# A change to a kernel

A Trainium2 kernel in raw Bass. Each change is traced through the code before it is run; then its result is given, and at the end why.

## The inputs

The reference program's inputs, by name, type and shape:

~~~text
x: float32 [2, 2048, 512]
cond_2048: float32 [2, 1024]
mask_BxS_ik0: int32 [2, 2048]
L0_cond_norm_scale: float32 [512]
L0_cond_norm_bias: float32 [512]
L0_cond_Wq: float32 [512, 512]
L0_cond_bq: float32 [512]
L0_cond_Wk: float32 [512, 512]
L0_cond_bk: float32 [512]
L0_cond_Wv: float32 [512, 512]
L0_cond_bv: float32 [512]
L0_cond_film_emb_W: float32 [1024, 1024]
L0_cond_film_emb_b: float32 [1024]
L0_cond_film_norm_scale: float32 [512]
L0_cond_film_norm_bias: float32 [512]
L0_cond_film_out_W: float32 [512, 512]
L0_cond_film_out_b: float32 [512]
~~~

## The kernel

This version passes the check below. Parts that the changes do not touch are left out, as marked.

~~~python
import concourse.bass as bass
from concourse import mybir
from contextlib import ExitStack
F32 = mybir.dt.float32
F32R = mybir.dt.float32r
I32 = mybir.dt.int32
ALU = mybir.AluOpType
ACT = mybir.ActivationFunctionType
AX = mybir.AxisListType
P = 128
HEADS = 16
LN_EPS = 1e-5
NEG = -3.0e38
MAX_FLOOR = -1.0e38
def cond_block(nc, x, emb, mask, ns, nb, wq, bq, wk, bk, wv, bv, wf, bf, fs, fb, wo, bo, out):
    B, SEQ, D = x.shape
    E = emb.shape[1]
    TILES = SEQ // P
    C = D // P
    DH = D // HEADS
    HB = P // DH
    EC = E // P
    YC = DH + 1
    GW = HB * YC
    BANK = 512
    x_t = x.rearrange("b (p i) d -> b i p d", i=TILES)
    out_t = out.rearrange("b (p i) d -> b i p d", i=TILES)
    wf_t = wf.rearrange("(p c) n -> c p n", c=EC)
    with ExitStack() as ctx:
        def sb(name, shape, dt=F32):
            return ctx.enter_context(nc.sbuf_tensor(name, shape, dt))
        def sem(name):
            return ctx.enter_context(nc.semaphore(name))
        PS = ctx.enter_context(nc.psum_tensor("PS", [P, 8, BANK], F32))
        Wh = {w: sb(f"W{w}_high", [P, C, D], F32R) for w in "kqvo"}
        Wl = {w: sb(f"W{w}_low", [P, C, D], F32R) for w in "kqvo"}
        z32 = sb("z32", [P, TILES, D])
        k32 = sb("k32", [P, TILES, D])
        eq = sb("eq", [P, TILES, D])
        xs = sb("xs", [P, 2, D])
        zT_h = sb("zT_high", [P, 2, C, P], F32R)
        zT_l = sb("zT_low", [P, 2, C, P], F32R)
        ek_h = sb("ek_high", [P, 2, D], F32R)
        ek_l = sb("ek_low", [P, 2, D], F32R)
        z_h = sb("z_high", [P, 2, D], F32R)
        z_l = sb("z_low", [P, 2, D], F32R)
# ... lines 47 to 62 stand in the diff
        VROWS = len(VECS) * C + C
        vec_c = sb("vec_c", [P, VROWS])
        ns_c, nb_c, bv_c, fs_c, fb_c = (vec_c[:, n * C:(n + 1) * C] for n in range(5))
        bf_c = vec_c[:, 5 * C:VROWS]
        cv_c = sb("cv_c", [P, C])
        emb_wide = sb("emb_zero", [P, EC, 1, B])
        mask_i = sb("mask_i", [P, B, TILES], I32)
        mneg = sb("mask_neg", [P, B, TILES])
        emb_s = sb("emb_s", [P, B, EC])
        emb_g = sb("emb_g", [P, EC, B])
        emb_hl = sb("emb_high_low", [P, EC, 4, B], F32R)
        emb_now = sb("emb_now", [P, 2, 4 * B], F32R)
# ... lines 75 to 91 stand in the diff
        yn = z32[:, 4:6, :]
        s32 = z32[:, 6:8, :]
        xb = z32[:, 8:10, :]
# ... lines 95 to 98 left out
        x_in = [sem("x_in_0"), sem("x_in_1")]
        w_in = {w: [sem(f"w{w}_in_{c}") for c in range(C if w in "kq" else 1)] for w in "kqvo"}
        bkq_in, vec_in, emb_in, mask_in, bo_in = (sem(n) for n in ("bkq_in", "vec_in", "emb_in", "mask_in", "bo_in"))
        wf_in = [sem("wf_in_0"), sem("wf_in_1")]
        wf_high, wf_low, emb_s1, embT_ready, film_mm, film_out = (
            sem(n) for n in ("wf_high", "wf_low", "emb_split", "emb_now_s", "film_mm", "film_out"))
        wv_scaled, wv_low = sem("wv_scaled"), sem("wv_low")
# ... lines 106 to 119 stand in the diff
        g_blk, den_done, rden_ready, gn_ready, gt_done, gth_ready, gtl_ready, at_done, r32_s, rh_s, r_ready = (
            sem(n) for n in ("g_blk", "den_done", "rden_ready", "gn_ready", "gt_done", "gth_ready", "gtl_ready",
                             "at_done", "r32_s", "rh_s", "r_ready"))
        te_done, eTh_ready, eTl_ready, y_done, rq_s, y_evac, mv2_ready, ve2_s, rstd2_ready, yn_ready = (
            sem(n) for n in ("te_done", "eTh_ready", "eTl_ready", "y_done", "rq_s", "y_evac", "mv2_ready",
                             "ve2_s", "rstd2_ready", "yn_ready"))
        ts_done, silu_ready, sh_ready, sl_ready, o_done, xb_ready, o_ready = (
            sem(n) for n in ("ts_done", "silu_ready", "sh_ready", "sl_ready", "o_done", "xb_ready", "o_ready"))
        def need(eng, s, value):
            if not isinstance(value, int) or value > 0:
                eng.wait_ge(s, value)
        def pipeline(eng, first, last, lo, hi, stages, extra={}):
            def step(s):
                if extra.get(s):
                    extra[s]()
                for offset, fn in stages:
                    if 0 <= s + offset < TILES:
                        fn(s + offset, (s + offset) % 2)
            for s in range(first, lo):
                step(s)
            with eng.Fori(lo // 2, hi // 2) as pair:
                for u in range(2):
                    for offset, fn in stages:
                        fn(pair * 2 + (u + offset), (u + offset) % 2)
# ... lines 144 to 149 stand in the diff
            def load_x(b, i, u):
                sp.dma_start(xs[:, u, :], x_t[b, i]).then_inc(x_in[u], 16)
            def load_w(w, src):
                src = src.rearrange("(c p) n -> p c n", p=P)
                if w in "kq":
                    for c in range(C):
                        sp.dma_start(w_raw[w][:, c, :], src[:, c, :]).then_inc(w_in[w][c], 16)
# ... lines 157 to 175 stand in the diff
                if b == 0:
                    for c in range(EC):
# ... lines 178 to 182 left out
                        else:
                            sp.wait_ge(wf_low, c - 1)
                        sp.dma_start(z32[:, u, :], wf_t[c][:, 0:D]).then_inc(wf_in[u], 16)
# ... lines 186 to 193 stand in the diff
                def reload(i, u):
                    sp.wait_ge(xb_ready, n0 + i - 1)
                    load_x(b, i, u)
# ... lines 197 to 202 left out
                        store(pair * 2 + u, u)
# ... lines 204 to 210 stand in the diff
                sp.wait_ge(out_st[u], 16 * B * TILES // 2)
        @block.gpsimd
        def _(pool):
# ... lines 214 to 226 left out
            g.affine_select(out=same_head[:, :, :], in_=same_head[:, :, :], compare_op=ALU.is_ge, fill=0.0,
                            base=DH - 1, pattern=[[DH, HB], [0, DH]], channel_multiplier=-1).then_inc(head_s, 1)
            def w_low_parts(w, high):
                for c in range(C):
# ... lines 231 to 253 stand in the diff
                                    ALU.subtract).then_inc(zl_ready, 1)
                def sum_ek(i, u):
                    pool.wait_ge(ek_ready, n0 + i + 1)
# ... lines 257 to 262 stand in the diff
                z_low(1, 1)
                sum_ek(1, 1)
                with pool.Fori(1, TILES // 2) as pair:
# ... lines 266 to 268 left out
                def rstd_y(i, u):
                    pool.wait_ge(mv2_ready, n0 + i + 1)
                    g.tensor_tensor(mv[:, u, 1:2], mv[:, u, 1:2], eps_c[:, :], ALU.add).then_inc(ve2_s, 1)
                    pool.wait_ge(ve2_s, n0 + i + 1)
                    g.tensor_tensor(rstd[:, u:u + 1], mv[:, u, 1:2], half_pow[:, :], ALU.pow).then_inc(rstd2_ready, 1)
                def s_low(i, u):
                    pool.wait_ge(sh_ready, n0 + i + 1)
                    g.tensor_tensor(ek_l[:, u, :], s32[:, u, :], ek_h[:, u, :].bitcast(F32),
                                    ALU.subtract).then_inc(sl_ready, 1)
# ... lines 278 to 288 stand in the diff
            for n, vec in enumerate(VECS):
                rows = vec.shape[0] // P
                act.dma_start(vec_rows[n * C:n * C + rows, :], vec.rearrange("(c p) -> c p", p=P)).then_inc(vec_in, 16)
            act.dma_start(emb_s[:, :, :], emb.rearrange("b (p c) -> p b c", c=EC)).then_inc(emb_in, 16)
            act.dma_start(bkq_b["k"], bk.partition_broadcast(P)).then_inc(bkq_in, 16)
# ... lines 294 to 306 stand in the diff
                for c in range(C):
                    if w in "kq":
                        act.wait_ge(w_in[w][c], 16)
                        a.activation(Wh[w][:, c, :], w_raw[w][:, c, :], ACT.Copy,
                                     scale=ns_c[:, c:c + 1]).then_inc(w_high, 1)
                    else:
                        if w == "v":
                            act.wait_ge(wv_scaled, c + 1)
# ... lines 315 to 320 stand in the diff
                    act.wait_ge(t_done, n0 + i + 1)
                    need(act, q_done, n0 + i - 1)
                    a.activation(zT_h[:, u, :, :], PS[:, 4 + u, :].rearrange("p (c t) -> p c t", c=C),
                                 ACT.Copy).then_inc(zTh_ready, 1)
# ... lines 325 to 331 left out
                def eT_keep(i, u):
                    if isinstance(i, int):
                        act.wait_ge(te_done, n0 + i + 1)
                    a.activation(eq[:, i, :], PS[:, 6 + u, :], ACT.Copy).then_inc(te_kept, 1)
# ... lines 336 to 354 stand in the diff
                    z_keep(3, 1)
                def p1_step(i, u):
                    if not isinstance(i, int):
                        act.wait_ge(te_done, n0 + i - 1)
                    zT_high(i + 1, 1 - u)
                    exp_q(i - 1, 1 - u)
# ... lines 361 to 366 stand in the diff
                    if b == 0 and i == 4:
                        high_parts("o")
# ... lines 369 to 416 left out
                if b == 0:
                    act.wait_ge(film_mm, EC)
# ... lines 419 to 424 stand in the diff
                    act.wait_ge(o_ready, n0)
# ... lines 426 to 442 left out
                for j in range(C):
# ... lines 444 to 464 stand in the diff
                        act.wait_ge(film_ready, 2)
                    need(act, sl_ready, n0 + i - 1)
                    for c in range(C):
                        a.activation(s32[:, u, c * P:(c + 1) * P], PS[:, 6, c * P:(c + 1) * P], ACT.Silu,
                                     bias=filmB[:, c, b:b + 1], scale=filmA[:, c, b:b + 1]).then_inc(silu_ready, 1)
                def s_high(i, u):
# ... lines 471 to 500 stand in the diff
                    if w == "o":
                        v.tensor_tensor(Wl[w][:, c, :], w_raw[w][:, c, :], Wh[w][:, c, :].bitcast(F32),
                                        ALU.subtract).then_inc(w_low, 1)
                    else:
                        v.scalar_tensor_tensor(out=Wl[w][:, c, :], in0=w_raw[w][:, c, :], scalar=ns_c[:, c:c + 1],
                                               in1=Wh[w][:, c, :].bitcast(F32), op0=ALU.mult,
# ... lines 507 to 580 stand in the diff
                        zT_low(b, pair * 2 + (u + 1), 1 - u)
                        normalize(b, pair * 2 + (u + 2), u)
# ... lines 583 to 631 left out
                with dve.Fori(2 + (b == 0) * EC // 2, TILES // 2 - 1) as pair:
                    for u in range(2):
                        ek_split(pair * 2 + u, u)
# ... lines 635 to 640 stand in the diff
                    dve.wait_ge(gth_ready, C * b + j + 1)
                    v.tensor_tensor(z_l[:, j % 2, :], PS[:, 4 + (j + 1) % 2, :], z_h[:, j % 2, :].bitcast(F32),
# ... lines 643 to 666 left out
                if b == 0:
# ... lines 668 to 677 left out
                    v.scalar_tensor_tensor(out=filmB[:, :, :], in0=filmT_s[:, 0:C, :], scalar=1.0,
                                           in1=fb_c.unsqueeze(2).broadcast_to([P, C, B]), op0=ALU.add,
                                           op1=ALU.mult).then_inc(film_out, 1)
# ... lines 681 to 694 stand in the diff
                    v.reciprocal(rq[:, u, :].rearrange("p (k h) -> p k h", k=2), y_ps[:, :, :, DH]).then_inc(rq_s, 1)
                    dve.wait_ge(rq_s, n0 + i + 1)
                    need(dve, ts_done, n0 + i - 1)
                    v.tensor_tensor(y32[:, u, :].rearrange("p (k h e) -> p k h e", k=2, e=DH), y_ps[:, :, :, 0:DH],
                                    rq[:, u, :].rearrange("p (k h) -> p k h", k=2).unsqueeze(3)
                                    .broadcast_to([P, 2, HEADS // 2, DH]), ALU.mult).then_inc(y_evac, 1)
                    dve.wait_ge(y_evac, n0 + i + 1)
                    v.bn_stats(bst[:, u, :], y32[:, u, :])
                    dve.drain()
                    v.bn_aggr(mv[:, u, :], bst[:, u, :]).then_inc(mv2_ready, 1)
                def y_norm(i, u):
                    dve.wait_ge(rstd2_ready, n0 + i + 1)
                    v.tensor_scalar(yn[:, u, :], y32[:, u, :], mv[:, u, 0:1], rstd[:, u:u + 1], ALU.subtract,
                                    ALU.mult).then_inc(yn_ready, 1)
                def result(i, u):
                    dve.wait_ge(o_done, n0 + i + 1)
                    dve.wait_ge(xb_ready, n0 + i + 1)
# ... lines 712 to 719 stand in the diff
                nc.tensor.matmul(out_ps, lh, rh, start=start, stop=False)
                nc.tensor.matmul(out_ps, lh, rl, start=False, stop=False)
                return nc.tensor.matmul(out_ps, ll, rh, start=False, stop=stop)
            def transposes(bank, src):
# ... lines 724 to 739 stand in the diff
            transpose_z(0, 0, 0)
            for b in range(B):
                n0 = b * TILES
                def project_k(i, u):
                    pe.wait_ge(zTl_ready, n0 + i + 1)
                    need(pe, k_evac, n0 + i - 1)
                    for c in range(C):
                        last = three(PS[:, u, :], zT_h[:, u, c, :], zT_l[:, u, c, :], Wh["k"][:, c, :],
                                     Wl["k"][:, c, :], c == 0, c == C - 1)
# ... lines 749 to 759 stand in the diff
                    pe.wait_ge(eq_ready, n0 + i + 1)
# ... lines 761 to 768 stand in the diff
                            pe.wait_ge(zTl_ready, 1)
# ... lines 770 to 794 stand in the diff
                    project_q(1, 1)
                    pe.wait_ge(o_ready, n0)
                    pe.wait_ge(silu_ready, C * n0)
                def p1_step(i, u):
                    transpose_z(b, i + 1, 1 - u)
                    transpose_e(i - 2, u)
# ... lines 801 to 806 stand in the diff
                        p1_step(pair * 2 + u, u)
# ... lines 808 to 820 left out
                def gram(i, u, first=False, final=False):
                    pe.wait_ge(ekl_ready, n0 + i + 1)
                    pe.wait_ge(zl_ready, n0 + i + 1)
# ... lines 824 to 830 stand in the diff
                            last.then_inc(g_blk, 1)
                        if final and j == 1:
                            sum_rows()
                    last.then_inc(g_done, 1)
                def sum_rows():
# ... lines 836 to 842 stand in the diff
                    pe.wait_ge(wf_low, c + 1)
# ... lines 844 to 919 left out
                def project_out(i, u):
# ... lines 921 to 924 left out
                    for c in range(C):
                        cols = slice(c * P, (c + 1) * P)
# ... lines 927 to 934 stand in the diff
def kernel(**inputs):
# ... lines 936 to 948 left out
~~~

## The check

Each version is built for the chip and then run in the instruction-level simulator with its race detector on. The run must end, and the outputs must be finite and agree with the reference within bounds. A version can fail by a data race, a semaphore race, a deadlock, NaN or inf, wrong values, a read of memory that it has not written, or a refusal by the build. The simulator fills memory that was never written with NaN and refuses most reads of bytes that still belong to an earlier tile. The race detector takes semaphore waits and drains, with what follows from them, as order. Queue order serves between TensorE's matmuls and transposes, except in the row-tile case below; on another engine it does not order a compute instruction's write after an earlier compute instruction's read, whatever the distance. It also counts as data races, when nothing orders them, two engines on one PSUM bank and 32-partition quadrant, reads included; two matmuls from different row tiles of one tiling mode into one bank and quadrant; and two Pool instructions in which different Q7 cores both read or both write the same 16 partitions, the cores being counted from each operand's start partition. A wait on an engine's compute instruction covers its earlier compute instructions. Most reads of SBUF or PSUM bytes last written under another tensor's name are refused, padding included.

## Change 1, to the kernel above

~~~diff
--- before.py
+++ after.py
@@ -47,16 +47,15 @@
         R32 = sb("attnT32", [P, C, HB, YC])
         R_h = sb("attnT_high", [P, C, HB, YC], F32R)
         R_l = sb("attnT_low", [P, C, HB, YC], F32R)
-        cq_hl = sb("cq_high_low", [P, D], F32R)
-        spread = sb("spread", [P, P], F32R)
         colbuf = sb("colbuf", [P, D])
         ck_b = sb("ck_rows", [P, D])
+        cq_b = sb("cq_rows", [P, D])
         es = sb("exp_q", [P, D])
         M_b = PS[:, 5, :]
         bo_b = sb("bo_rows", [P, D])
         ident = sb("ident", [P, P])
         same_head = sb("same_head", [P, HB, DH])
-        ones = sb("ones", [P, 1])
+        ones = sb("ones", [P, P])
         half_pow = sb("half_pow", [P, 1])
         eps_c = sb("eps_c", [P, 1])
         VECS = (ns, nb, bv, fs, fb, bf)
@@ -75,17 +74,16 @@
         filmT_s = sb("film_cols", [P, 2 * C, B])
         filmA = sb("filmA", [P, C, B])
         filmB = sb("filmB", [P, C, B])
-        bst = sb("bn_parts", [P, 2, 6])
-        mv = sb("mean_var", [P, 2, 2])
-        rstd = sb("rstd", [P, 2])
+        bst = sb("bn_parts", [P, 4, 6])
+        mv = sb("mean_var", [P, 4, 2])
+        rstd = sb("rstd", [P, 4])
         qm = sb("q_max", [P, 2, HEADS])
         mcol = sb("k_max_col", [P, C])
         rden = sb("rden", [P, C])
         rq = sb("rq", [P, 2, HEADS])
         w_raw = {"k": k32[:, 8:12, :], "q": k32[:, 12:16, :], "v": eq[:, 8:12, :], "o": eq[:, 12:16, :]}
         bkq_b = {"k": z32[:, 8, :], "q": z32[:, 9, :]}
-        cq_b = z32[:, 10, :]
-        nbB = z32[:, 11, :].rearrange("p (c t) -> p c t", c=C)
+        nbW = {"k": z32[:, 4:8, :], "q": eq[:, 4:8, :], "v": k32[:, 4:8, :]}
         vec_rows = z32[0:VROWS, 12, 0:P]
         film = z32[0:2 * B, 12:14, :]
         y32 = z32[:, 2:4, :]
@@ -106,14 +104,16 @@
         out_st = [sem("out_st_0"), sem("out_st_1")]
         consts, pow_s, ident_s, head_s = sem("consts"), sem("pow_s"), sem("ident_s"), sem("head_s")
         w_high, w_low = sem("w_high"), sem("w_low")
-        vecT, vec_ready, nbB_s, cps_done, ckq_s, cv_s = sem("vecT"), sem("vec_ready"), sem("nb_wide_s"), sem("c_ps_done"), sem("ckq_s"), sem("cv_s")
+        vecT, vec_ready, nbW_s, nbsum_s, cps_done, ckq_s, cv_s = (
+            sem(n) for n in ("vecT", "vec_ready", "nb_times_w", "nb_sum", "c_ps_done", "ckq_s", "cv_s"))
+        next_in = [sem("next_x_in_0"), sem("next_x_in_1")]
         mneg_s, emb_ready, film_row, filmT, film_ready = (
             sem(n) for n in ("mneg_s", "emb_ready", "film_row", "filmT", "film_ready"))
         mv_ready, ve_s, rstd_ready, z_ready, z_kept, te_kept = (
             sem(n) for n in ("mv_ready", "ve_s", "rstd_ready", "z_ready", "z_kept", "te_kept"))
         t_done, zTh_ready, zTl_ready = sem("t_done"), sem("zTh_ready"), sem("zTl_ready")
-        k_done, k_evac, kmax_s, q_done, qmax_s, qsub_s, eq_ready = (
-            sem(n) for n in ("k_done", "k_evac", "kmax_s", "q_done", "qmax_s", "qsub_s", "eq_ready"))
+        k_done, k_evac, kmax_s, q_done, q_evac, qmax_s, qsub_s, eq_ready = (
+            sem(n) for n in ("k_done", "k_evac", "kmax_s", "q_done", "q_evac", "qmax_s", "qsub_s", "eq_ready"))
         mt1, mcol_s, mbig_s, mt2 = (sem(n) for n in ("mt1", "mcol_s", "mbig_s", "mt2"))
         ks_ready, ek_ready, ekh_s, ekl_ready, zh_ready, zl_ready, acc_s, g_done = (
             sem(n) for n in ("ks_ready", "ek_ready", "ekh_s", "ekl_ready", "zh_ready", "zl_ready", "acc_s", "g_done"))
@@ -144,6 +144,13 @@
             for s in range(hi, last):
                 step(s)
         P4_STEPS = (-3, TILES + 1, 4, TILES - 4)
+        LOADS = TILES - 1
+        def x_arrived(eng, b, i, u, p4):
+            eng.wait_ge(x_in[u], 16 * (b * LOADS + p4 * TILES // 2 + 1) + 8 * (i - u))
+        def z_at(b, i, u):
+            return z32[:, i, :] if b and isinstance(i, int) and i < 2 else xs[:, u, :]
+        def kept(b):
+            return b * TILES - 2 * max(b - 1, 0)
         block = ctx.enter_context(nc.Block())
         @block.sync
         def _(sp):
@@ -157,19 +164,21 @@
                 else:
                     sp.dma_start(w_raw[w], src).then_inc(w_in[w][0], 16)
             load_x(0, 0, 0)
+            load_x(0, 1, 1)
             load_w("k", wk)
-            load_x(0, 1, 1)
             load_w("q", wq)
             load_w("v", wv)
             load_w("o", wo)
             for b in range(B):
                 n0 = b * TILES
+                kept0 = kept(b) - 2 * (b > 0)
                 def load_p1(i, u):
-                    need(sp, t_done, n0 + i - 1)
-                    need(sp, z_kept, n0 + i - 1)
+                    sp.wait_ge(t_done, n0 + i - 1)
+                    sp.wait_ge(z_kept, kept0 + i - 1)
                     load_x(b, i, u)
-                for i in range(2, 4):
-                    load_p1(i, i % 2)
+                if b == 0:
+                    for i in range(2, 4):
+                        load_p1(i, i % 2)
                 with sp.Fori(2, TILES // 2) as pair:
                     for u in range(2):
                         load_p1(pair * 2 + u, u)
@@ -186,8 +195,15 @@
                         sp.dma_start(k32[:, u, :], wf_t[c][:, D:2 * D]).then_inc(wf_in[u], 16)
                 for i in range(2):
                     sp.wait_ge(t_done, n0 + TILES)
-                    sp.wait_ge(z_kept, n0 + TILES)
+                    sp.wait_ge(z_kept, kept0 + TILES)
                     load_x(b, i, i)
+                if b + 1 < B:
+                    sp.wait_ge(zh_ready, n0 + TILES)
+                    sp.wait_ge(zl_ready, n0 + TILES)
+                    if b == 0:
+                        sp.wait_ge(wf_low, EC)
+                    for i in range(2):
+                        sp.dma_start(z32[:, i, :], x_t[b + 1, i]).then_inc(next_in[i], 16)
                 def store(i, u):
                     sp.wait_ge(o_ready, n0 + i + 1)
                     sp.dma_start(out_t[b, i], ob[:, u, :]).then_inc(out_st[u], 16)
@@ -204,7 +220,7 @@
                 if b + 1 < B:
                     for i in range(2):
                         sp.wait_ge(xb_ready, n0 + TILES - 1 + i)
-                        load_x(b + 1, i, i)
+                        load_x(b + 1, 2 + i, i)
                 for i in range(TILES - 2, TILES):
                     store(i, i % 2)
             for u in range(2):
@@ -231,23 +247,46 @@
                     pool.wait_ge(w_high, high + c + 1)
                     g.tensor_tensor(Wl[w][:, c, :], w_raw[w][:, c, :], Wh[w][:, c, :].bitcast(F32),
                                     ALU.subtract).then_inc(wv_low, 1)
+            def nb_sum(n, w):
+                for c in range(1, C):
+                    pool.wait_ge(nbW_s, n * C + c + 1)
+                    if c > 1:
+                        pool.wait_ge(nbsum_s, n * (C - 1) + c - 1)
+                    g.tensor_tensor(nbW[w][:, 0, :], nbW[w][:, 0, :], nbW[w][:, c, :], ALU.add).then_inc(nbsum_s, 1)
             for b in range(B):
                 n0 = b * TILES
-                def rstd_p1(i, u):
+                def rstd_x(i, slot):
                     pool.wait_ge(mv_ready, n0 + i + 1)
-                    g.tensor_tensor(mv[:, u, 1:2], mv[:, u, 1:2], eps_c[:, :], ALU.add).then_inc(ve_s, 1)
+                    g.tensor_tensor(mv[:, slot, 1:2], mv[:, slot, 1:2], eps_c[:, :], ALU.add).then_inc(ve_s, 1)
                     pool.wait_ge(ve_s, n0 + i + 1)
-                    g.tensor_tensor(rstd[:, u:u + 1], mv[:, u, 1:2], half_pow[:, :], ALU.pow).then_inc(rstd_ready, 1)
-                for i in range(6):
-                    rstd_p1(i, i % 2)
-                if b == 0:
-                    w_low_parts("v", 2 * C)
-                    rstd_p1(6, 0)
-                    w_low_parts("o", 3 * C)
-                    rstd_p1(7, 1)
-                with pool.Fori(3 + (b == 0), TILES // 2) as pair:
+                    g.tensor_tensor(rstd[:, slot:slot + 1], mv[:, slot, 1:2], half_pow[:, :],
+                                    ALU.pow).then_inc(rstd_ready, 1)
+                def q_shift(i, u):
+                    pool.wait_ge(qmax_s, n0 + i + 1)
+                    q3 = eq[:, i, :].rearrange("p (h d) -> p h d", d=DH)
+                    g.tensor_tensor(q3, q3, qm[:, u, :].unsqueeze(2).broadcast_to([P, HEADS, DH]),
+                                    ALU.subtract).then_inc(qsub_s, 1)
+                if b == 0:
+                    rstd_x(0, 0)
+                    rstd_x(1, 1)
+                    nb_sum(0, "k")
+                    nb_sum(1, "q")
+                rstd_x(2, 0)
+                q_shift(0, 0)
+                rstd_x(3, 1)
+                if b == 0:
+                    nb_sum(2, "v")
+                q_shift(1, 1)
+                for i in range(2, 6):
+                    rstd_x(i + 2, i % 2)
+                    if b == 0 and i >= 4:
+                        w_low_parts("vo"[i - 4], (i - 2) * C)
+                    q_shift(i, i % 2)
+                with pool.Fori(3, TILES // 2 - 1) as pair:
                     for u in range(2):
-                        rstd_p1(pair * 2 + u, u)
+                        rstd_x(pair * 2 + (u + 2), u)
+                        q_shift(pair * 2 + u, u)
+                q_shift(TILES - 2, 0)
                 def z_low(i, u):
                     pool.wait_ge(zh_ready, n0 + i + 1)
                     g.tensor_tensor(z_l[:, u, :], z32[:, i, :], z_h[:, u, :].bitcast(F32),
@@ -257,6 +296,7 @@
                     need(pool, acc_s, n0 + i)
                     g.tensor_tensor(colbuf[:, :], colbuf[:, :], k32[:, i, :], ALU.add).then_inc(acc_s, 1)
                 z_low(0, 0)
+                q_shift(TILES - 1, 1)
                 pool.wait_ge(mt2, b + 1)
                 pool.wait_ge(ek_ready, n0 + 1)
                 g.tensor_copy(colbuf[:, :], k32[:, 0, :]).then_inc(acc_s, 1)
@@ -278,11 +318,21 @@
                 def residual(i, u):
                     if isinstance(i, int) and i == 0:
                         pool.wait_ge(bo_in, 16)
-                    pool.wait_ge(x_in[u], 16 * (b * TILES + TILES // 2 + 1) + 8 * (i - u))
+                    x_arrived(pool, b, i, u, True)
                     need(pool, o_ready, n0 + i - 1)
                     g.tensor_tensor(xb[:, u, :], xs[:, u, :], bo_b[:, :], ALU.add).then_inc(xb_ready, 1)
                 pool.wait_ge(gt_done, C * (b + 1))
-                pipeline(pool, *P4_STEPS, [(2, rstd_y), (1, s_low), (1, residual)])
+                pipeline(pool, -3, TILES - 3, *P4_STEPS[2:], [(2, rstd_y), (1, s_low), (1, residual)])
+                more = b + 1 < B
+                residual(TILES - 2, 0)
+                if more:
+                    rstd_x(TILES, 2)
+                rstd_y(TILES - 1, 1)
+                s_low(TILES - 2, 0)
+                residual(TILES - 1, 1)
+                if more:
+                    rstd_x(TILES + 1, 3)
+                s_low(TILES - 1, 1)
         @block.scalar
         def _(act):
             a = nc.scalar
@@ -294,13 +344,10 @@
             act.dma_start(bkq_b["q"], bq.partition_broadcast(P)).then_inc(bkq_in, 16)
             act.dma_start(mask_i[:, :, :], mask.rearrange("b (p i) -> p b i", i=TILES)).then_inc(mask_in, 16)
             act.dma_start(bo_b[:, :], bo.partition_broadcast(P)).then_inc(bo_in, 16)
-            act.wait_ge(emb_in, 16)
-            for b in range(B):
-                a.activation(emb_g[:, :, b], emb_s[:, b, :], ACT.Silu).then_inc(emb_ready, 1)
             def high_parts(w):
                 act.wait_ge(vec_ready, 1)
                 if w == "v":
-                    act.wait_ge(cv_s, 1)
+                    act.wait_ge(nbW_s, 3 * C)
                     for c in range(C):
                         a.activation(w_raw[w][:, c, :], w_raw[w][:, c, :], ACT.Copy,
                                      scale=ns_c[:, c:c + 1]).then_inc(wv_scaled, 1)
@@ -315,6 +362,12 @@
                         else:
                             act.wait_ge(w_in[w][0], 16)
                         a.activation(Wh[w][:, c, :], w_raw[w][:, c, :], ACT.Copy).then_inc(w_high, 1)
+            def nb_times(w):
+                for c in range(C):
+                    if w == "v" and c == 0:
+                        act.wait_ge(w_in[w][0], 16)
+                    a.activation(nbW[w][:, c, :], w_raw[w][:, c, :], ACT.Copy,
+                                 scale=nb_c[:, c:c + 1]).then_inc(nbW_s, 1)
             for b in range(B):
                 n0 = b * TILES
                 def zT_high(i, u):
@@ -336,19 +389,22 @@
                 if b == 0:
                     zT_high(0, 0)
                     high_parts("k")
+                    nb_times("k")
+                    high_parts("q")
+                    zT_high(1, 1)
                     z_keep(0, 0)
-                    high_parts("q")
+                    nb_times("q")
                     z_keep(1, 1)
-                    zT_high(1, 1)
                     z_keep(2, 0)
                     zT_high(2, 0)
+                    nb_times("v")
+                    act.wait_ge(emb_in, 16)
+                    for batch in range(B):
+                        a.activation(emb_g[:, :, batch], emb_s[:, batch, :], ACT.Silu).then_inc(emb_ready, 1)
                     exp_q(0, 0)
                     z_keep(3, 1)
                 else:
-                    zT_high(1, 1)
-                    for u in range(2):
-                        act.wait_ge(out_st[u], 8 * n0)
-                    act.wait_ge(o_done, n0)
+                    act.wait_ge(yn_ready, n0)
                     z_keep(2, 0)
                     zT_high(2, 0)
                     exp_q(0, 0)
@@ -361,6 +417,16 @@
                     eT_keep(i - 2, u)
                     z_keep(i + 2, u)
                 for i in range(2, 6):
+                    if b == 0 and i == 2:
+                        act.wait_ge(nbsum_s, C - 1)
+                        act.wait_ge(cps_done, 1)
+                    if b and i == 2:
+                        act.wait_ge(ts_done, n0)
+                    if b and i == 4:
+                        act.wait_ge(sl_ready, n0)
+                        act.wait_ge(o_ready, n0)
+                        for slot in range(2):
+                            act.wait_ge(out_st[slot], 8 * n0)
                     p1_step(i, i % 2)
                     if b == 0 and i == 3:
                         high_parts("v")
@@ -419,6 +485,15 @@
                     act.wait_ge(zl_ready, TILES - 2)
                     for half in range(2):
                         a.activation(film[:, half, :], PS[0:2 * B, 6 + half, :], ACT.Copy).then_inc(film_row, 1)
+                def eT_high(i, u):
+                    need(act, y_done, n0 + i - 1)
+                    a.activation(zT_h[:, u, :, :], eq[:, i, :].rearrange("p (c t) -> p c t", c=C),
+                                 ACT.Copy).then_inc(eTh_ready, 1)
+                act.wait_ge(q_done, n0 + TILES)
+                if b == 0:
+                    act.wait_ge(film_mm, EC)
+                for i in range(2):
+                    eT_high(i, i)
                 act.wait_ge(rden_ready, b + 1)
                 if b:
                     act.wait_ge(xb_ready, n0)
@@ -444,21 +519,11 @@
                     if j + 1 < C:
                         scale_g(j + 1)
                     gt_high(j)
-                def eT_high(i, u):
-                    need(act, y_done, n0 + i - 1)
-                    if isinstance(i, int) and i < 2:
-                        act.wait_ge(q_done, n0 + TILES)
-                    a.activation(zT_h[:, u, :, :], eq[:, i, :].rearrange("p (c t) -> p c t", c=C),
-                                 ACT.Copy).then_inc(eTh_ready, 1)
-                def next_zT():
-                    act.wait_ge(z_ready, n0 + TILES + 1)
-                    a.activation(z32[:, 0, :], xs[:, 0, :], ACT.Copy).then_inc(z_kept, 1)
-                    act.wait_ge(t_done, n0 + TILES + 1)
-                    act.wait_ge(y_done, n0 + TILES)
-                    a.activation(zT_h[:, 0, :, :], PS[:, 4, :].rearrange("p (c t) -> p c t", c=C),
+                def next_zT(i):
+                    act.wait_ge(t_done, n0 + TILES + i + 1)
+                    act.wait_ge(y_done, n0 + TILES - 1 + i)
+                    a.activation(zT_h[:, i, :, :], PS[:, 4 + i, :].rearrange("p (c t) -> p c t", c=C),
                                  ACT.Copy).then_inc(zTh_ready, 1)
-                    act.wait_ge(z_ready, n0 + TILES + 2)
-                    a.activation(z32[:, 1, :], xs[:, 1, :], ACT.Copy).then_inc(z_kept, 1)
                 def silu(i, u):
                     act.wait_ge(ts_done, n0 + i + 1)
                     if isinstance(i, int) and i == 0:
@@ -471,30 +536,47 @@
                     act.wait_ge(silu_ready, (i + n0 + 1) * C)
                     need(act, o_done, n0 + i - 1)
                     a.activation(ek_h[:, u, :], s32[:, u, :], ACT.Copy).then_inc(sh_ready, 1)
-                pipeline(act, *P4_STEPS, [(3, eT_high), (1, silu), (1, s_high)],
-                         {TILES - 1: b + 1 < B and next_zT})
+                pipeline(act, -1, *P4_STEPS[1:], [(3, eT_high), (1, silu), (1, s_high)],
+                         {TILES - 2: b + 1 < B and (lambda: next_zT(0)),
+                          TILES - 1: b + 1 < B and (lambda: next_zT(1))})
         @block.vector
         def _(dve):
             v = nc.vector
             v.memset(ones[:, :], 1.0).then_inc(consts, 1)
             v.memset(R32[:, :, :, :], 0.0).then_inc(r32_s, 1)
-            v.memset(nbB[:, :, :], 1.0 / 64).then_inc(nbB_s, 1)
-            dve.wait_ge(nbB_s, 1)
-            v.tensor_copy(spread[:, :], nbB[:, 0, :]).then_inc(nbB_s, 1)
-            dve.wait_ge(nbB_s, 2)
+            def first_of_next(b, i):
+                return b > 0 and isinstance(i, int) and i < 2
             def stats(b, i, u):
-                dve.wait_ge(x_in[u], 16 * (b * TILES + 1) + 8 * (i - u))
-                v.bn_stats(bst[:, u, :], xs[:, u, :])
+                slot = u
+                if first_of_next(b, i):
+                    dve.wait_ge(next_in[i], 16 * b)
+                    slot = 2 + i
+                else:
+                    x_arrived(dve, b, i, u, False)
+                v.bn_stats(bst[:, slot, :], z_at(b, i, u))
                 dve.drain()
-                v.bn_aggr(mv[:, u, :], bst[:, u, :]).then_inc(mv_ready, 1)
+                v.bn_aggr(mv[:, slot, :], bst[:, slot, :]).then_inc(mv_ready, 1)
             def normalize(b, i, u):
+                slot = 2 + i if first_of_next(b, i) else u
                 dve.wait_ge(rstd_ready, b * TILES + i + 1)
-                v.tensor_scalar(xs[:, u, :], xs[:, u, :], mv[:, u, 0:1], rstd[:, u:u + 1], ALU.subtract,
-                                ALU.mult).then_inc(z_ready, 1)
+                v.tensor_scalar(z_at(b, i, u), z_at(b, i, u), mv[:, slot, 0:1], rstd[:, slot:slot + 1],
+                                ALU.subtract, ALU.mult).then_inc(z_ready, 1)
             def zT_low(b, i, u):
                 dve.wait_ge(zTh_ready, b * TILES + i + 1)
                 v.tensor_tensor(zT_l[:, u, :, :], PS[:, 4 + u, :].rearrange("p (c t) -> p c t", c=C),
                                 zT_h[:, u, :, :].bitcast(F32), ALU.subtract).then_inc(zTl_ready, 1)
+            def k_out(b, i, u):
+                dve.wait_ge(k_done, b * TILES + i + 1)
+                v.scalar_tensor_tensor(out=k32[:, i, :], in0=PS[:, u, :], scalar=mneg[:, b, bass.ds(i, 1)],
+                                       in1=ck_b[:, :], op0=ALU.add, op1=ALU.add).then_inc(k_evac, 1)
+                dve.wait_ge(k_evac, b * TILES + i + 1)
+                if isinstance(i, int) and i == 0:
+                    if b:
+                        dve.wait_ge(den_done, b)
+                    v.tensor_copy(colbuf[:, :], k32[:, 0, :]).then_inc(kmax_s, 1)
+                else:
+                    dve.wait_ge(kmax_s, b * TILES + i)
+                    v.tensor_tensor(colbuf[:, :], colbuf[:, :], k32[:, i, :], ALU.max).then_inc(kmax_s, 1)
             def low_parts(w, at):
                 for c in range(C):
                     dve.wait_ge(w_high, C * at + c + 1)
@@ -507,74 +589,63 @@
                                                op1=ALU.subtract).then_inc(w_low, 1)
             stats(0, 0, 0)
             normalize(0, 0, 0)
+            stats(0, 1, 1)
+            normalize(0, 1, 1)
             dve.wait_ge(vecT, 1)
             v.tensor_copy(vec_c[:, :], PS[:, 7, 0:VROWS]).then_inc(vec_ready, 1)
             dve.wait_ge(vec_ready, 1)
-            for c in range(C):
-                v.tensor_copy(nbB[:, c, :], nb_c[:, c:c + 1].broadcast_to([P, P])).then_inc(nbB_s, 1)
-            dve.wait_ge(mask_in, 16)
-            v.tensor_scalar(mneg[:, :, :], mask_i[:, :, :], 1.0, NEG, ALU.is_equal, ALU.mult).then_inc(mneg_s, 1)
             zT_low(0, 0, 0)
             low_parts("k", 0)
-            stats(0, 1, 1)
-            normalize(0, 1, 1)
             low_parts("q", 1)
-            dve.wait_ge(bkq_in, 32)
-            dve.wait_ge(cps_done, 1)
-            v.tensor_tensor(ck_b[:, :], PS[:, 6, :], bkq_b["k"], ALU.add).then_inc(ckq_s, 1)
-            dve.wait_ge(cps_done, 2)
-            v.tensor_tensor(cq_b, PS[:, 7, :], bkq_b["q"], ALU.add).then_inc(ckq_s, 1)
-            dve.wait_ge(ckq_s, 2)
-            v.tensor_copy(cq_hl[:, :], cq_b).then_inc(ckq_s, 1)
-            dve.wait_ge(ckq_s, 3)
-            v.tensor_tensor(cq_hl[P // 2:P, :], z32[P // 2:P, 10, :], cq_hl[P // 2:P, :].bitcast(F32),
-                            ALU.subtract).then_inc(ckq_s, 1)
             for b in range(B):
                 n0 = b * TILES
-                def k_out(i, u):
-                    dve.wait_ge(k_done, n0 + i + 1)
-                    v.scalar_tensor_tensor(out=k32[:, i, :], in0=PS[:, u, :], scalar=mneg[:, b, bass.ds(i, 1)],
-                                           in1=ck_b[:, :], op0=ALU.add, op1=ALU.add).then_inc(k_evac, 1)
-                def k_max(i, u):
-                    dve.wait_ge(k_evac, n0 + i + 1)
-                    if isinstance(i, int) and i == 0:
-                        if b:
-                            dve.wait_ge(den_done, b)
-                        v.tensor_copy(colbuf[:, :], k32[:, 0, :]).then_inc(kmax_s, 1)
-                    else:
-                        dve.wait_ge(kmax_s, n0 + i)
-                        v.tensor_tensor(colbuf[:, :], colbuf[:, :], k32[:, i, :], ALU.max).then_inc(kmax_s, 1)
                 def q_out(i, u):
                     dve.wait_ge(q_done, n0 + i + 1)
-                    q_ps = PS[:, 2 + u, :].rearrange("p (h d) -> p h d", d=DH)
-                    v.tensor_reduce(qm[:, u, :], q_ps, axis=AX.X, op=ALU.max).then_inc(qmax_s, 1)
-                    dve.wait_ge(qmax_s, n0 + i + 1)
-                    v.tensor_tensor(eq[:, i, :].rearrange("p (h d) -> p h d", d=DH), q_ps,
-                                    qm[:, u, :].unsqueeze(2).broadcast_to([P, HEADS, DH]),
-                                    ALU.subtract).then_inc(qsub_s, 1)
+                    v.tensor_tensor(eq[:, i, :], PS[:, 2 + u, :], cq_b[:, :], ALU.add).then_inc(q_evac, 1)
+                    dve.wait_ge(q_evac, n0 + i + 1)
+                    need(dve, qsub_s, n0 + i - 1)
+                    v.tensor_reduce(qm[:, u, :], eq[:, i, :].rearrange("p (h d) -> p h d", d=DH), axis=AX.X,
+                                    op=ALU.max).then_inc(qmax_s, 1)
                 def k_stage(i, u):
-                    k_out(i, u)
-                    k_max(i, u)
-                if b:
-                    zT_low(b, 0, 0)
+                    k_out(b, i, u)
+                if b == 0:
+                    dve.wait_ge(mask_in, 16)
+                    v.tensor_scalar(mneg[:, :, :], mask_i[:, :, :], 1.0, NEG, ALU.is_equal,
+                                    ALU.mult).then_inc(mneg_s, 1)
+                    stats(b, 2, 0)
+                    zT_low(b, 1, 1)
+                    normalize(b, 2, 0)
+                    dve.wait_ge(bkq_in, 32)
+                    dve.wait_ge(cps_done, 1)
+                    v.tensor_tensor(ck_b[:, :], PS[:, 6, :], bkq_b["k"], ALU.add).then_inc(ckq_s, 1)
+                    dve.wait_ge(ckq_s, 1)
+                    dve.wait_ge(mneg_s, 1)
+                    k_stage(0, 0)
+                    dve.wait_ge(cps_done, 2)
+                    v.tensor_tensor(cq_b[:, :], PS[:, 7, :], bkq_b["q"], ALU.add).then_inc(ckq_s, 1)
+                    dve.wait_ge(ckq_s, 2)
+                else:
+                    stats(b, 2, 0)
+                    normalize(b, 2, 0)
                     dve.wait_ge(eTl_ready, n0)
-                for i in range(2):
-                    stats(b, i + 2, i)
-                    zT_low(b, i + 1, 1 - i)
-                    normalize(b, i + 2, i)
-                    k_stage(i, i)
-                    q_out(i, i)
-                    if b == 0 and i == 0:
-                        dve.wait_ge(cv_s, 1)
-                        v.tensor_tensor(cv_c[:, :], PS[:, 7, 0:C], bv_c[:, :], ALU.add).then_inc(cv_s, 1)
-                        dve.wait_ge(emb_ready, B)
-                        v.memset(emb_wide[:, :, :, :], 0.0).then_inc(emb_s1, 1)
-                        v.tensor_copy(emb_hl[:, :, 0, :], emb_g[:, :, :]).then_inc(emb_s1, 1)
-                        dve.wait_ge(emb_s1, 2)
-                        v.tensor_tensor(emb_hl[:, :, 1, :], emb_g[:, :, :], emb_hl[:, :, 0, :].bitcast(F32),
-                                        ALU.subtract).then_inc(emb_s1, 1)
-                        v.tensor_copy(emb_hl[:, :, 2, :], emb_g[:, :, :]).then_inc(emb_s1, 1)
-                        v.tensor_copy(emb_hl[:, :, 3, :], emb_wide[:, :, 0, :]).then_inc(emb_s1, 1)
+                q_out(0, 0)
+                stats(b, 3, 1)
+                zT_low(b, 2, 0)
+                normalize(b, 3, 1)
+                k_stage(1, 1)
+                q_out(1, 1)
+                if b == 0:
+                    dve.wait_ge(cv_s, 1)
+                    v.tensor_tensor(cv_c[:, :], PS[:, 7, 0:C], bv_c[:, :], ALU.add).then_inc(cv_s, 1)
+                    dve.wait_ge(emb_ready, B)
+                    v.memset(emb_wide[:, :, :, :], 0.0).then_inc(emb_s1, 1)
+                    v.tensor_copy(emb_hl[:, :, 0, :], emb_g[:, :, :]).then_inc(emb_s1, 1)
+                    dve.wait_ge(emb_s1, 2)
+                    v.tensor_tensor(emb_hl[:, :, 1, :], emb_g[:, :, :], emb_hl[:, :, 0, :].bitcast(F32),
+                                    ALU.subtract).then_inc(emb_s1, 1)
+                    v.tensor_copy(emb_hl[:, :, 2, :], emb_g[:, :, :]).then_inc(emb_s1, 1)
+                    v.tensor_copy(emb_hl[:, :, 3, :], emb_wide[:, :, 0, :]).then_inc(emb_s1, 1)
+                    dve.wait_ge(nbsum_s, 3 * (C - 1))
                 with dve.Fori(1, TILES // 2 - 1) as pair:
                     for u in range(2):
                         stats(b, pair * 2 + (u + 2), u)
@@ -635,6 +706,12 @@
                         k_shift(pair * 2 + (u + 2), u)
                 ek_split(TILES - 2, 0)
                 ek_split(TILES - 1, 1)
+                def eT_low(i, u):
+                    dve.wait_ge(eTh_ready, n0 + i + 1)
+                    v.tensor_tensor(zT_l[:, u, :, :], eq[:, i, :].rearrange("p (c t) -> p c t", c=C),
+                                    zT_h[:, u, :, :].bitcast(F32), ALU.subtract).then_inc(eTl_ready, 1)
+                for i in range(2):
+                    eT_low(i, i)
                 dve.wait_ge(den_done, b + 1)
                 v.reciprocal(rden[:, :], PS[:, 4, 0:C]).then_inc(rden_ready, 1)
                 for j in range(C):
@@ -681,14 +758,9 @@
                     dve.wait_ge(film_out, 3)
                     v.tensor_tensor(filmB[:, :, :], filmB[:, :, :], filmT_s[:, C:2 * C, :],
                                     ALU.add).then_inc(film_ready, 1)
-                def eT_low(i, u):
-                    dve.wait_ge(eTh_ready, n0 + i + 1)
-                    v.tensor_tensor(zT_l[:, u, :, :], eq[:, i, :].rearrange("p (c t) -> p c t", c=C),
-                                    zT_h[:, u, :, :].bitcast(F32), ALU.subtract).then_inc(eTl_ready, 1)
-                def next_z():
-                    for i in range(2):
-                        stats(b + 1, i, i)
-                        normalize(b + 1, i, i)
+                def eT_low_from_2(i, u):
+                    if not isinstance(i, int) or i >= 2:
+                        eT_low(i, u)
                 def y_out(i, u):
                     dve.wait_ge(y_done, n0 + i + 1)
                     y_ps = y_bank(u).rearrange("p k (h e) -> p k h e", e=YC)
@@ -712,8 +784,26 @@
                     if not isinstance(i, int) or n0 + i >= 2:
                         dve.wait_ge(out_st[u], 8 * (n0 + i - u))
                     v.tensor_tensor(ob[:, u, :], PS[:, 5 + 2 * u, :], xb[:, u, :], ALU.add).then_inc(o_ready, 1)
-                pipeline(dve, *P4_STEPS, [(3, eT_low), (2, y_out), (-1, result), (2, y_norm)],
-                         {TILES - 1: b + 1 < B and next_z})
+                pipeline(dve, -2, TILES - 3, *P4_STEPS[2:], [(3, eT_low_from_2), (2, y_out), (-1, result), (2, y_norm)])
+                more = b + 1 < B
+                if more:
+                    stats(b + 1, 0, 0)
+                y_out(TILES - 1, 1)
+                if more:
+                    normalize(b + 1, 0, 0)
+                result(TILES - 4, 0)
+                y_norm(TILES - 1, 1)
+                if more:
+                    stats(b + 1, 1, 1)
+                    zT_low(b + 1, 0, 0)
+                result(TILES - 3, 1)
+                if more:
+                    normalize(b + 1, 1, 1)
+                result(TILES - 2, 0)
+                if more:
+                    k_out(b + 1, 0, 0)
+                    zT_low(b + 1, 1, 1)
+                result(TILES - 1, 1)
         @block.tensor
         def _(pe):
             def three(out_ps, lh, ll, rh, rl, start, stop):
@@ -724,16 +814,14 @@
                 for c in range(C):
                     last = nc.tensor.transpose(PS[:, bank, c * P:(c + 1) * P], src[:, c * P:(c + 1) * P], ident[:, :])
                 return last
-            def bias_rows(w, bank):
-                for c in range(C):
-                    pe.wait_ge(w_in[w][c], 16)
-                    last = nc.tensor.matmul(PS[:, bank, :], nbB[:, c, :], w_raw[w][:, c, :], start=(c == 0),
-                                            stop=(c == C - 1))
-                last.then_inc(cps_done, 1)
+            def bias_rows(n, w, bank):
+                pe.wait_ge(nbsum_s, (n + 1) * (C - 1))
+                nc.tensor.matmul(PS[:, bank, :], ones[:, :], nbW[w][:, 0, :], start=True,
+                                 stop=True).then_inc(cps_done, 1)
             def transpose_z(b, i, u):
                 pe.wait_ge(z_ready, b * TILES + i + 1)
                 need(pe, zTl_ready, b * TILES + i - 1)
-                transposes(4 + u, xs[:, u, :]).then_inc(t_done, 1)
+                transposes(4 + u, z_at(b, i, u)).then_inc(t_done, 1)
             pe.wait_ge(ident_s, 2)
             pe.wait_ge(vec_in, 16 * len(VECS))
             nc.tensor.transpose(PS[:, 7, 0:VROWS], vec_rows, ident[0:VROWS, 0:VROWS]).then_inc(vecT, 1)
@@ -749,11 +837,12 @@
                     last.then_inc(k_done, 1)
                 def project_q(i, u, part=slice(0, C)):
                     if part.start == 0:
-                        need(pe, qsub_s, n0 + i - 1)
-                        nc.tensor.matmul(PS[:, 2 + u, :], spread[:, :], cq_hl[:, :], start=True, stop=False)
+                        need(pe, q_evac, n0 + i - 1)
                     for c in range(part.start, part.stop):
+                        if b == 0 and isinstance(i, int) and i == 0:
+                            pe.wait_ge(w_low, C + c + 1)
                         last = three(PS[:, 2 + u, :], zT_h[:, u, c, :], zT_l[:, u, c, :], Wh["q"][:, c, :],
-                                     Wl["q"][:, c, :], False, c == C - 1)
+                                     Wl["q"][:, c, :], c == 0, c == C - 1)
                     if part.stop == C:
                         last.then_inc(q_done, 1)
                 def transpose_e(i, u):
@@ -761,8 +850,7 @@
                     need(pe, te_kept, n0 + i - 1)
                     transposes(6 + u, es[:, :]).then_inc(te_done, 1)
                 if b == 0:
-                    pe.wait_ge(nbB_s, 2 + C)
-                    bias_rows("k", 6)
+                    transpose_z(0, 1, 1)
                     for c in range(C):
                         pe.wait_ge(w_low, c + 1)
                         if c == 0:
@@ -770,25 +858,20 @@
                         last = three(PS[:, 0, :], zT_h[:, 0, c, :], zT_l[:, 0, c, :], Wh["k"][:, c, :],
                                      Wl["k"][:, c, :], c == 0, c == C - 1)
                     last.then_inc(k_done, 1)
-                    transpose_z(0, 1, 1)
-                    bias_rows("q", 7)
+                    project_q(0, 0)
+                    pe.wait_ge(consts, 1)
                     project_k(1, 1)
-                    pe.wait_ge(w_low, 2 * C)
-                    pe.wait_ge(ckq_s, 4)
-                    project_q(0, 0)
+                    bias_rows(0, "k", 6)
                     transpose_z(0, 2, 0)
-                    pe.wait_ge(w_in["v"][0], 16)
+                    bias_rows(1, "q", 7)
+                    project_q(1, 1)
+                    pe.wait_ge(nbsum_s, 3 * (C - 1))
+                    pe.wait_ge(ckq_s, 2)
                     for j in range(C):
-                        for c in range(C):
-                            last = nc.tensor.matmul(PS[:, 7, j:j + 1], w_raw["v"][:, c, j * P:(j + 1) * P],
-                                                    nb_c[:, c:c + 1], start=(c == 0), stop=(c == C - 1))
+                        last = nc.tensor.matmul(PS[:, 7, j:j + 1], nbW["v"][:, 0, j * P:(j + 1) * P],
+                                                ones[:, 0:1], start=True, stop=True)
                     last.then_inc(cv_s, 1)
-                    project_q(1, 1)
-                    pe.wait_ge(cv_s, 2)
                 else:
-                    pe.wait_ge(o_ready, n0 - 1)
-                    transpose_z(b, 1, 1)
-                    project_k(0, 0)
                     project_q(0, 0)
                     transpose_z(b, 2, 0)
                     project_k(1, 1)
@@ -801,6 +884,8 @@
                     project_k(i, u)
                     project_q(i, u)
                 for i in range(2, 4):
+                    if b == 0 and i == 3:
+                        pe.wait_ge(cv_s, 2)
                     p1_step(i, i % 2)
                 with pe.Fori(2, TILES // 2 - 1) as pair:
                     for u in range(2):
@@ -824,7 +909,7 @@
                     for j in range(C):
                         cols = slice(j * P, (j + 1) * P)
                         if first and j >= 2:
-                            pe.wait_ge(qsub_s, n0 + TILES - 3 + j)
+                            pe.wait_ge(q_evac, n0 + TILES - 3 + j)
                         last = three(PS[:, j, :], ek_h[:, u, cols], ek_l[:, u, cols], z_h[:, u, :], z_l[:, u, :],
                                      first, final)
                         if final and j < C - 1:
@@ -836,7 +921,7 @@
                     pe.wait_ge(acc_s, n0 + TILES)
                     pe.wait_ge(consts, 1)
                     for j in range(C):
-                        last = nc.tensor.matmul(PS[:, 4, j:j + 1], colbuf[:, j * P:(j + 1) * P], ones[:, :],
+                        last = nc.tensor.matmul(PS[:, 4, j:j + 1], colbuf[:, j * P:(j + 1) * P], ones[:, 0:1],
                                                 start=True, stop=True)
                     last.then_inc(den_done, 1)
                 def film_rows(c, u):
@@ -927,8 +1012,13 @@
                         last = three(PS[:, 5 + 2 * u, :], ek_h[:, u, cols], ek_l[:, u, cols], Wh["o"][:, c, :],
                                      Wl["o"][:, c, :], c == 0, c == C - 1)
                     last.then_inc(o_done, 1)
+                def next_k():
+                    project_k(TILES, 0)
+                    pe.wait_ge(o_ready, n0 + TILES - 1)
+                    transpose_z(b + 1, 1, 1)
                 pipeline(pe, *P4_STEPS, [(2, attend), (1, transpose_y), (0, project_out)],
-                         {TILES - 1: b + 1 < B and (lambda: transpose_z(b + 1, 0, 0))})
+                         {TILES - 2: b + 1 < B and (lambda: transpose_z(b + 1, 0, 0)),
+                          TILES - 1: b + 1 < B and next_k})
 _INS = ["x", "cond_2048", "mask_BxS_ik0", "L0_cond_norm_scale", "L0_cond_norm_bias", "L0_cond_Wq", "L0_cond_bq",
         "L0_cond_Wk", "L0_cond_bk", "L0_cond_Wv", "L0_cond_bv", "L0_cond_film_emb_W", "L0_cond_film_emb_b",
         "L0_cond_film_norm_scale", "L0_cond_film_norm_bias", "L0_cond_film_out_W", "L0_cond_film_out_b"]
~~~

### Trace

1. Hunks in order.
- Tensors: `cq_hl`/`spread` go; `cq_b` becomes its own tensor; `ones` becomes [P, P]; `bst`, `mv`, `rstd` get 4 slots; `nbW` lies on z32[4:8], eq[4:8], k32[4:8].
- Semaphores: `nbW_s`, `nbsum_s`, `next_in`, `q_evac` added. Helpers: `LOADS`, `x_arrived`, `z_at`, `kept`.
- SP: the next batch's tiles 0 and 1 go to z32[0:2]; tiles 2 and 3 go to xs at the batch tail.
- Pool: `nb_sum`, `rstd_x`, `q_shift`; the P4 pipeline is cut at TILES-3, with a hand-written tail.
- ACT: `nb_times`, emb Silu moved, `eT_high(0/1)` hoisted, `next_zT(i)`, new batch-start waits.
- DVE: `k_out` hoisted, `q_out` adds `cq_b`, `eT_low(0/1)` hoisted, P4 cut at TILES-3, with a hand-written tail.
- PE: bias rows through `ones`, `cv` through `nbW["v"]`, `next_k`, `transpose_z(b+1,0,0)` one step earlier.

2. Do the x counts still match? Write T for TILES. Batch 0 loads each xs slot T/2 + T/2 = T times; each later batch loads T-1 times. For b=1, tile 2 is load T+1 of slot 0. `x_arrived` asks 16*((T-1)+1)+8*2 = 16*(T+1). In P4 of b=1, tile 0 is load T+(T/2-1)+1 = T+T/2; the formula gives (T-1)+T/2+1, the same. Batch 2, tile 2: 2T-1 loads come before it, and 2(T-1)+1+1 = 2T is asked. The counts close.

3. Does `z_kept` match? Batch 0 adds T; batch 1 keeps only tiles from 2. After tile i the count is T+i-1. `kept0` is T-2 for b=1, so `load_p1(4)` waits for T+1, which is `z_keep(2)`, ACT's read of that xs slot. Correct.

4. Are the `nbW` areas free when tiles 4 to 7 arrive? z32[4] is written by `z_keep(4)` in ACT's `p1_step(2)`, after `act.wait_ge(nbsum_s, C - 1)` and `act.wait_ge(cps_done, 1)`. eq[4] is written by DVE's `q_out(4)`, after `cps_done` 2. k32[4] follows `cv_s` 1. All the readers are covered. In `nb_sum`, each repeated Pool access to nbW[0] waits for the previous `nbsum_s` value.

5. May DVE overwrite w_raw["v"] in eq[8] before Pool has made its low parts? In `q_out(8)` the write to eq comes before that call's own `qsub_s` wait. `q_out(7)`, however, already waited for `qsub_s` ≥ 6, which is `q_shift(5)`, and both `w_low_parts` calls come before that on Pool. A wait on an engine's compute instruction covers its earlier compute instructions, so this closes.

6. Does the start of batch 0 progress? PE transposes tiles 0 and 1, then runs K(0), Q(0), K(1). K(1) needs `zT_low(0,1,1)`, issued after `stats(0,2,0)`, which needs tile 2 and so ACT's `z_keep(0,0)`. ACT reaches that after the k and q high parts and `zT_high(1,1)`. Pool does `rstd_x(2,0)` after two `nb_sum` calls, whose inputs come from ACT without tile 2's normalization. DVE then gets `cps_done` 1 and 2 from PE. No cycle here.

7. `ones` is [P, P] and its memset signals `consts`; PE waits for that before `bias_rows`. Operands are fp32 in SBUF and each output fits one bank. The `cv` matmuls are single start/stop groups on separate columns, so no partial sum is lost by the bit clearing that the Trainium skill's PSUM page describes.

8. Batch tail, with `more` true. The DVE call is `pipeline(dve, -2, TILES - 3, *P4_STEPS[2:], ...)`, so lo=4, hi=T-4, last=T-3. The final step is s=T-4. It runs `eT_low_from_2(T-1)`, `y_out(T-2)`, `result(T-5)` through offset -1, and `y_norm(T-2)`. After this `o_ready` can reach n0+T-4, because `result(k)` makes it n0+k+1.

9. DVE then issues in order: `stats(b + 1, 0, 0)`, `y_out(TILES - 1, 1)`, `normalize(b + 1, 0, 0)`, and only then `result(TILES - 4, 0)`. The normalize begins with `dve.wait_ge(rstd_ready, b * TILES + i + 1)`, with arguments b+1 and 0: it asks for n0+T+1.

10. Who makes that increment? `rstd_ready` is raised only in `rstd_x`; the y path raises `rstd2_ready`. Batch b's P1 calls end at n0+T. The next one is Pool's `rstd_x(TILES, 2)`.

11. What stands in front of it on Pool? Pool's pipeline also ends with s=T-4: `rstd_y(T-2)`, `s_low(T-3)`, `residual(T-3)`. That last residual needs `o_ready` ≥ n0+T-4, which `result(T-5)` supplies. Next comes `residual(TILES - 2, 0)`, containing `need(pool, o_ready, n0 + i - 1)`, so `o_ready` ≥ n0+T-3. That is the increment of `result(T-4)`.

12. Could another engine supply it? The printed `o_ready` increment is in DVE's `result`, and `result(T-4)` sits behind the blocked normalize. Pool's `rstd_x(T, 2)` sits behind the blocked residual. A wait in an engine's own stream holds everything after it. The cycle is: DVE normalize waits for Pool `rstd_x(T)`; Pool is held at `residual(T-2)`; that waits for DVE `result(T-4)`; that is behind DVE normalize. No timing opens it.

13. Could the off-by-one be mistaken? With T=16, n0=0: the pipeline's last step is 12 and its result is tile 11, so `o_ready`=12. `residual(14)` asks 13. `normalize(1,0,0)` asks `rstd_ready` 17, while 16 have been made. The residual's wait is really needed: xb slot 0 holds tile 12 until `result(12)` reads it. Before the change, `result(12)` ran at DVE step 13 behind only `y_out(15)`, with no wait on a later Pool instruction.

14. Does it require two batches? `more = b + 1 < B` guards both sides. The loops and prefetches over b+1 are meant for B above 1, and B is 2 by the printed shape of `x`. With B=1 the cycle would be absent.

15. Remaining tail, briefly. `next_zT(0)` waits for attend(T-2) through `y_done`. `project_k(TILES, 0)` waits for `zTl_ready` n0+T+1, issued after `y_out(T-1)`, so the y banks are drained. `transpose_z(b+1,1,1)` takes bank 5 after `o_ready` n0+T-1, which is `result(T-2)`. These are ordered but never reached. Names on left-out lines, such as where `ob` lies, cannot be judged.

16. Weighing: the counts, the nbW overlays and the bank reuse close. The Pool/DVE cycle at the end of batch 0 is certain on every schedule with B above 1, and precedes every engine's loop pass for batch 1. The forecast is a deadlock.

Verdict before the run: it deadlocks (chance of passing: 4 in 100).

### Result

The version deadlocked.

~~~text
DeadlockException: Deadlock detected!
simulate(): machine quiescent with 12 timeline(s) still parked — deadlock:
  Core 0: DVE waits for PL, PL waits for DVE.
  The program has branches, so an instruction said to be still to come may never run.
  Core 0: DVE is stuck at I-2351 (TensorScalarPtr, kernel.py:562): rstd_ready (Sem151) is 16 and must be >= 17. PL I-599 (TensorTensor, kernel.py:262) would add 1, but comes 2 instructions after I-595, where PL is stuck; 9 more instructions would add to it.
  Core 0: PL is stuck at I-595 (TensorTensor, kernel.py:323): o_ready (Sem205) is 12 and must be >= 13. DVE I-2355 (TensorTensor, kernel.py:786) would add 1, but comes 2 instructions after I-2351, where DVE is stuck; 13 more instructions would add to it.
  Core 0: PE is stuck at I-3926 (EventSemaphore, just before kernel.py:815): z_ready (Sem152) is 16 and must be >= 17. DVE I-2351 
~~~

## Trying a fix

Steps 9 to 12 found this: DVE's `rstd_ready` is 16 of 17, and Pool's `o_ready` is 12 of 13. The repair lets Pool issue `rstd_x(TILES, 2)` before `residual(TILES - 2, 0)`; its input needs only `stats(b + 1, 0, 0)`. DVE's interleaving stays. The PE line is cut.

~~~diff
--- before.py
+++ after.py
@@ -325,7 +325,7 @@
                 pipeline(pool, -3, TILES - 3, *P4_STEPS[2:], [(2, rstd_y), (1, s_low), (1, residual)])
                 more = b + 1 < B
-                residual(TILES - 2, 0)
                 if more:
                     rstd_x(TILES, 2)
+                residual(TILES - 2, 0)
                 rstd_y(TILES - 1, 1)
                 s_low(TILES - 2, 0)
~~~

Pool now waits for `stats(b + 1, 0, 0)`, which DVE issues before its blocked normalize. Then `result(TILES - 4, 0)` frees the residual, and `result(TILES - 3, 1)` frees the later residual before `normalize(b + 1, 1, 1)`. The slots 2 and 3 stay apart from the y statistics. The counts do not change. The remaining risk is a race or wrong overlay in batch 1 on a left-out line, which the first run never reached. Chance of passing: 74 in 100.

The patched version passed the check.

The run confirms that the cycle is gone: batch 1 is entered, and its counts, waits and the later tail pass the check (not run on a chip). The patch cures the fault and drops no wait. It gives up one freedom: `residual(TILES - 2, 0)` now stands behind the wait of `rstd_x(TILES, 2)` for the next batch's statistics. The code shows another place where the cycle could be cut, DVE's own order of `normalize(b + 1, 0, 0)` and `result(TILES - 4, 0)`.

## Why change 1 failed

The rule comes from the code and the message: each engine meets its own waits in order, so a wait is never met when its only supply stands, on a partner engine, behind a wait that only a later instruction of the first engine can meet.

Before the change, `next_z` ran at DVE's step `TILES - 1`, after `result(TILES - 3)`, the last result that a `residual` of that batch waits for. Pool could therefore finish its residuals and reach the next batch's statistics.

A chip would be harmed too: the Trainium skill's page on debugging hangs lists an unsatisfiable set of semaphore waits as a cause of a hang. Not run on a chip.

The trace in hindsight. Steps 8 to 12 decided it, and the numbers of step 13 held. The first result agrees with step 14: B is above 1, since the guarded instructions were reached. It also shows that batch 0's start (step 6) does not hang. The failing version never ran the batch 1 side of steps 2 and 3 or the later tail of step 15; the patched version ran both, and the check found no fault in them. That pass also means that the place of `ob`, which step 15 left open, raised no fault, though its line is still left out.

To carry over. When next-batch work is threaded into a hand-written pipeline tail on two engines, write both tails side by side and check that the instruction supplying each cross-engine wait does not stand behind a wait that needs the partner's later instruction.
